# A change to a kernel

A Trainium2 kernel in Tile for eight cores. Each change is traced through the code before it is run; then its result is given, and at the end why.

## The inputs

From the reference program:

~~~python
kernel_name = 'mk_cond_resid_d2_seqx_r2_7f5997'
_drawn_inputs = setup_float32
def setup_float32(seed: int=0):
    np.random.seed(seed)
    _w = jnp.asarray
    def _rec_inputs():
        import jax
        import jax.numpy as jnp
        _rk = jax.random.key(0)
        x = -0.000125 + 0.9999 * jax.random.normal(jax.random.fold_in(_rk, 1), (8, 512, 512), jnp.float32)
        _lenS = 512 - jax.random.randint(jax.random.fold_in(_rk, 7), (8,), 0, max(1, 512 // 4) + 1, jnp.int32)
        _lenS2 = 512 - jax.random.randint(jax.random.fold_in(_rk, 8), (8,), 0, max(1, 512 // 4) + 1, jnp.int32)
        cond_1024 = 0.00513981 + 1.0024 * jax.random.normal(jax.random.fold_in(_rk, 11), (8, 512), jnp.float32)
        return (x, cond_1024)
    x, cond_1024 = _rec_inputs()
    def _L0_cond_setup():
        import jax, jax.numpy as jnp
        import numpy as np
        IN_FEATURES = 512
        OUT_FEATURES = 512
        BATCH = 32
        SEQ = 512
        EPS = 1e-08
        key = jax.random.key(0)
        k1, k2, k3 = jax.random.split(key, 3)
        Efou = jax.random.normal(k1, (BATCH, SEQ, IN_FEATURES), dtype=jnp.float32)
        y = jax.random.normal(k2, (BATCH, IN_FEATURES), dtype=jnp.float32)
        weight = jax.random.normal(k3, (IN_FEATURES, OUT_FEATURES), dtype=jnp.float32)
        return {'Efou': Efou, 'y': y, 'weight': weight}
    _L0_cond_all = _L0_cond_setup()
    _L0_cond_in = {k: v for k, v in _L0_cond_all.items() if k in ('weight',)}
    del _L0_cond_all
    def _L1_cond_setup():
        import jax, jax.numpy as jnp
        import numpy as np
        EPS = 1e-08
        key = jax.random.key(0)
        ks = jax.random.split(key, 8)
        B, S, D, H = (8, 1024, 512, 512)
        scale = 1.0 / np.sqrt(D)
        return {'input_seq': jax.random.normal(ks[0], (B, S, D), dtype=jnp.float32), 'initial_hidden': jax.random.normal(ks[1], (B, H), dtype=jnp.float32), 'W_f': jax.random.normal(ks[2], (H, D), dtype=jnp.float32) * scale, 'b_f': jnp.zeros((H,), dtype=jnp.float32), 'W_i': jax.random.normal(ks[3], (H, D), dtype=jnp.float32) * scale, 'b_i': jnp.zeros((H,), dtype=jnp.float32), 'W_h': jax.random.normal(ks[4], (H, D), dtype=jnp.float32) * scale, 'b_h': jnp.zeros((H,), dtype=jnp.float32)}
    _L1_cond_all = _L1_cond_setup()
    _L1_cond_in = {k: v for k, v in _L1_cond_all.items() if k in ('W_f', 'b_f', 'W_i', 'b_i', 'W_h', 'b_h')}
    del _L1_cond_all
    return {'x': x, 'cond_1024': cond_1024, 'L0_cond_weight': _L0_cond_in['weight'], 'L1_cond_W_f': _L1_cond_in['W_f'], 'L1_cond_b_f': _L1_cond_in['b_f'], 'L1_cond_W_i': _L1_cond_in['W_i'], 'L1_cond_b_i': _L1_cond_in['b_i'], 'L1_cond_W_h': _L1_cond_in['W_h'], 'L1_cond_b_h': _L1_cond_in['b_h']}
def setup_float32(seed=0):
    import zlib
    import numpy as np
    out = dict(_drawn_inputs(seed))
    spreads = {'L1_cond_b_f': (0.0, 0.8), 'L1_cond_b_i': (0.0, 0.8), 'L1_cond_b_h': (0.0, 0.8)}
    factors = {'L1_cond_W_f': 6.228, 'L1_cond_W_i': 7.557, 'L1_cond_W_h': 4.47}
    for name, (base, spread) in spreads.items():
        noise = np.random.default_rng([zlib.crc32(name.encode()), seed]).standard_normal(out[name].shape)
        drawn = base * np.exp(spread * noise) if base else spread * noise
        out[name] = jnp.asarray(drawn.astype(out[name].dtype))
    for name, factor in factors.items():
        out[name] = (out[name] * factor).astype(out[name].dtype)
    return out
def setup_inputs():
    return {k: jnp.asarray(v).astype(jnp.bfloat16) for k, v in setup_float32(0).items()}
~~~

## The kernel

This version passes the check below.

~~~python
import math
from concourse import mybir
import concourse.bass as bass
from concourse.libnrt import (
    PhysicalAddress,
    get_dma_mask_from_physical,
    logical_to_physical_core_id,
)
ACT = mybir.ActivationFunctionType
OP = mybir.AluOpType
ET = mybir.EngineType
BF = mybir.dt.bfloat16
F32 = mybir.dt.float32
F16 = mybir.dt.float16
EPS = 1e-8
P = 128
S = 512
D = 512
HC = 256
NH = D // HC
CORES = 8
NT = D // P
WARM = 5
def input_shard_spec():
    b = ("core_a", "core_b", "hbm")
    gate = (None, ("core_b", "hbm"))
    return {
        "x": (b, None, None),
        "cond_1024": (b, None),
        "L1_cond_W_f": gate,
        "L1_cond_W_i": gate,
        "L1_cond_W_h": gate,
    }
def _target(arm):
    base = arm.logical - arm.logical % CORES
    return [
        logical_to_physical_core_id(base + r, arm.node_id_4, trn_type="TRN2")
        for r in range(CORES)
    ]
def kernel(tc, ins, outs):
    nc = tc.nc
    out = outs[0]
    x, cond, W = ins["x"], ins["cond_1024"], ins["L0_cond_weight"]
    gate_w = [ins["L1_cond_W_f"], ins["L1_cond_W_i"], ins["L1_cond_W_h"]]
    gate_b = [ins["L1_cond_b_f"], ins["L1_cond_b_i"], ins["L1_cond_b_h"]]
    V, A, G, T = nc.vector, nc.scalar, nc.gpsimd, nc.tensor
    with (
        tc.sbuf_pool(name="sb", bufs=1) as sb,
        tc.tile_pool(name="ps", bufs=1, space=bass.MemoryType.PSUM) as ps,
    ):
        def t(name, shape, dt=BF):
            return sb.tile(shape, dt, name=name)
        def bank(tag, bufs):
            def make(name, shape=(P, 512), dt=F32):
                return ps.tile(list(shape), dt, name=name, tag=tag, bufs=bufs)
            return make
        atile, gtile = bank("a", 4), bank("g", 4)
        small = t("small", [4 * NT, P])
        gn = t("gn", [P, 3, NH, P])
        xn = t("xn", [P, 4, D])
        wn = t("wn", [P, 4, D])
        xv = x[0].rearrange("(c p) i -> p c i", p=P)
        wv = W.rearrange("(k p) o -> p k o", p=P)
        pid = nc.sync.partition_id()
        row = pid // 4
        for g in range(3):
            gv = gate_w[g].rearrange("(a t p) q -> p t a q", a=NH, p=P)
            nc.sync.dma_start(out=gn[:, g], in_=gv[:, bass.ds(row, 1)].rearrange("p t a q -> p (t a) q"))
        for c in range(2):
            nc.sync.dma_start(out=xn[:, 2 * c : 2 * c + 2], in_=xv[:, 2 * c : 2 * c + 2])
        nc.scalar.dma_start(out=small[0:NT], in_=cond.rearrange("u (k q) -> (u k) q", q=P))
        for g in range(3):
            nc.scalar.dma_start(out=small[(g + 1) * NT : (g + 2) * NT], in_=gate_b[g].rearrange("(k q) -> k q", q=P))
        for k in range(4):
            nc.sync.dma_start(out=wn[:, k], in_=wv[:, k])
        ident = t("ident", [P, P])
        ones = t("ones", [P, 512])
        epsc = t("epsc", [P, 1], F32)
        epsq = t("epsq", [P, 1], F32)
        cb = t("cb", [P, 4 * NT], F32)
        ys = t("ys", [P, NT], F32)
        mine = [t(f"mine{hh}", [P, 3 * P]) for hh in range(NH)]
        every = [t(f"every{hh}", [P, CORES, 3 * P]) for hh in range(NH)]
        xT = t("xT", [P, 4, S])
        ws = t("ws", [P, 4, D])
        wsq = t("wsq", [P, 4, D])
        dl = t("dl", [P, NT], F32)
        dd = t("dd", [P, NT], F32)
        x1T = t("x1T", [P, 4, S])
        x1m = t("x1m", [P, 2, S])
        dh0 = t("dh0", [P, NT, P])
        big = [[t(f"big{hh}{pr}", [P, CORES, 2, HC]) for pr in range(2)] for hh in range(NH)]
        res = [[t(f"res{hh}{pr}", [P, 2, HC]) for pr in range(2)] for hh in range(NH)]
        H = [
            dict(
                f=t(f"f{n}", [P, S], F32),
                i=t(f"i{n}", [P, S], F32),
                s=t(f"s{n}", [P, S], F32),
                F=t(f"F{n}", [P, S], F32),
                lg=t(f"lg{n}", [P, S], F32),
                lF=t(f"lF{n}", [P, S], F32),
                pre=t(f"pre{n}", [P, S + 1], F32),
                gi=t(f"gi{n}", [P, S]),
                ic=t(f"ic{n}", [P, S]),
                icg=t(f"icg{n}", [P, S]),
                er=t(f"er{n}", [P, S]),
                ep=t(f"ep{n}", [P, S]),
                rn=t(f"rn{n}", [P, S]),
                hid=t(f"hid{n}", [P, S]),
            )
            for n in range(NT)
        ]
        pieces = [(hh, pr) for hh in range(NH) for pr in range(2)]
        with (
            tc.collective(
                replica_groups=[list(range(CORES))],
                shared_outs=[e[:] for e in every] + [big[hh][pr][:] for hh, pr in pieces],
                sems=NH + len(pieces),
            ) as cc,
            tc.manual_schedule(engines={ET.PE, ET.Activation, ET.DVE, ET.Pool}),
        ):
            A.preload_act_table_set("natural_log_exp_and_others")
            G.memset(ident[:], 0.0)
            G.affine_select(out=ident[:], in_=ident[:], compare_op=OP.not_equal, fill=1.0, base=0, pattern=[[-1, P]], channel_multiplier=1)
            V.memset(ones[:], 1.0)
            V.memset(epsc[:], EPS)
            V.memset(epsq[:], EPS * EPS)
            for n in range(NT):
                V.memset(H[n]["pre"][:, 0:1], 0.0)
            warm = gtile("warm")
            def warmup(n):
                for _ in range(n):
                    T.matmul(warm[:], ones[:, 0:P], ones[:], start=True, stop=True)
            warmup(WARM)
            cbp = gtile("cbp", (P, 4 * NT), BF)
            T.transpose(cbp[:], small[:], ident[0 : 4 * NT, 0 : 4 * NT])
            V.tensor_copy(cb[:], cbp[:])
            V.tensor_scalar(ys[:], cbp[:, 0:NT], 1.0 / math.sqrt(D), None, OP.mult)
            for hh in range(NH):
                mp = gtile(f"mp{hh}", (P, 3 * P), BF)
                for g in range(3):
                    T.transpose(mp[:, g * P : (g + 1) * P], gn[:, g, hh], ident[:])
                V.tensor_copy(mine[hh][:], mp[:])
                cc.remote_dma_broadcast_einops(every[hh][:], mine[hh][:], remote_sem=cc.sems[hh], repeat="R p f -> S p R f")
            for hh in range(NH):
                cc.wait_inc(cc.sems[hh], 16, acquire=[every[hh][:]])
            for k in range(4):
                xp = gtile(f"xp{k}", (P, 512), BF)
                for c in range(4):
                    T.transpose(xp[:, c * P : (c + 1) * P], xn[:, c, k * P : (k + 1) * P], ident[:])
                (V.tensor_copy if k % 2 == 0 else A.copy)(xT[:, k, :], xp[:])
            for n in range(NT):
                V.tensor_scalar(dh0[:, n], ident[:], cb[:, n : n + 1], None, OP.mult)
            x1p = [atile(f"x1p{o}") for o in range(4)]
            vps = gtile("vps")
            for k in range(4):
                V.tensor_scalar(ws[:, k], wn[:, k], ys[:, k : k + 1], None, OP.mult)
                if k % 2 == 0:
                    A.activation(wsq[:, k], wn[:, k], ACT.Square, scale=ys[:, k : k + 1])
                else:
                    V.tensor_tensor(wsq[:, k], ws[:, k], ws[:, k], OP.mult)
                for o in range(4):
                    if k == 3 and o == 2:
                        for v in range(4):
                            for q in range(4):
                                T.matmul(vps[:, v : v + 1], wsq[:, q, v * P : (v + 1) * P], ones[:, 0:1], start=(q == 0), stop=(q == 3))
                    T.matmul(x1p[o][:], ws[:, k, o * P : (o + 1) * P], xT[:, k, :], start=(k == 0), stop=(k == 3))
            A.activation(dl[:], vps[:, 0:NT], ACT.Ln, bias=epsc[:])
            A.activation(dd[:], dl[:], ACT.Exp, scale=-0.5)
            for o in (1, 3):
                A.activation(x1m[:, o // 2], x1p[o][:], ACT.Identity, scale=dd[:, o : o + 1])
            for o in range(4):
                if o % 2 == 0:
                    V.scalar_tensor_tensor(x1T[:, o], x1p[o][:], dd[:, o : o + 1], xT[:, o], OP.mult, OP.add)
                else:
                    V.tensor_tensor(x1T[:, o], x1m[:, o // 2], xT[:, o], OP.add)
            def gate(p, g, n, ks):
                hh, ht = divmod(n, 2)
                for k in ks:
                    T.matmul(p[:], every[hh][:, ht * 4 + k, g * P : (g + 1) * P], x1T[:, k], start=(k == 0), stop=(k == 3))
            def bias(g, n):
                return cb[:, (g + 1) * NT + n : (g + 1) * NT + n + 1]
            def sigmoid(p, g, n):
                A.activation(H[n]["fi"[g]][:], p[:], ACT.Sigmoid, bias=bias(g, n))
            def sums(n, eng):
                h = H[n]
                eng.tensor_tensor(h["s"][:], h["f"][:], h["i"][:], OP.add)
                V.scalar_tensor_tensor(h["F"][:], h["i"][:], EPS, h["f"][:], OP.mult, OP.add)
            def logs(n):
                h = H[n]
                A.activation(h["lg"][:], h["s"][:], ACT.Ln, bias=epsc[:])
                A.activation(h["lF"][:], h["F"][:], ACT.Ln, bias=epsq[:])
                V.tensor_tensor_scan(h["pre"][:, 1:], h["lF"][:], h["lg"][:], 0.0, OP.add, OP.subtract)
            def cand(n):
                h = H[n]
                cp = atile(f"cp{n}")
                gate(cp, 2, n, range(4))
                return cp
            def cand_dve(n, cp):
                h = H[n]
                V.scalar_tensor_tensor(h["ic"][:], cp[:], bias(2, n), h["i"][:], OP.add, OP.mult)
            def inv(n):
                h = H[n]
                A.activation(h["gi"][:], h["lg"][:], ACT.Exp, scale=-1.0)
                V.tensor_tensor(h["icg"][:], h["ic"][:], h["gi"][:], OP.mult)
            def decay(n):
                h = H[n]
                A.activation(h["er"][:], h["pre"][:, 0:S], ACT.Exp, scale=-1.0, bias=h["pre"][:, S : S + 1])
                V.tensor_tensor(h["rn"][:], h["icg"][:], h["er"][:], OP.mult)
            def carry(n):
                h = H[n]
                A.activation(h["ep"][:], h["pre"][:, 1:], ACT.Exp)
            def hidden(n, pr):
                h = H[n]
                lo, hi = pr * 2 * P, (pr + 1) * 2 * P
                start = h["hid"][:, lo - 1 : lo] if pr else 0.0
                V.tensor_tensor_scan(h["hid"][:, lo:hi], h["rn"][:, lo:hi], ones[:, lo:hi], start, OP.add, OP.mult)
            def out_piece(hh, pr, eng):
                op = atile(f"op{hh}{pr}", (P, 2, HC))
                for j in range(2):
                    sl = slice((2 * pr + j) * P, (2 * pr + j + 1) * P)
                    for ht in range(2):
                        n = 2 * hh + ht
                        oc = op[:, j, ht * P : (ht + 1) * P]
                        T.matmul(oc, x1T[:, n, sl], ident[:], start=(ht == 0), stop=False)
                        T.matmul(oc, H[n]["ep"][:, sl], dh0[:, n], start=False, stop=False)
                        T.matmul(oc, H[n]["hid"][:, sl], ident[:], start=False, stop=(ht == 1))
                eng(res[hh][pr][:], op[:])
                n = 2 * hh + pr
                for arm in tc.SwitchCoreId([ET.Pool], n=512):
                    if arm.logical % CORES == 0:
                        continue
                    phys = _target(arm)
                    to = PhysicalAddress.from_phys(phys[0], node_id=arm.node_id_4)
                    cc.remote_dma(
                        big[hh][pr][:, arm.logical % CORES],
                        res[hh][pr][:],
                        remote_sem=cc.sems[NH + n],
                        pid=to.pnc,
                        routing_id=to.rid,
                        dma_engine_mask=get_dma_mask_from_physical(int(arm) % 128, phys[0]),
                    )
            A.preload_act_table_set("sigmoid_and_others")
            gp = [gtile(f"gp{n}{g}") for n in range(2) for g in range(2)]
            for k in range(2):
                for m in range(4):
                    gate(gp[m], m % 2, m // 2, [k])
            for n in range(2):
                for g in range(2):
                    gate(gp[2 * n + g], g, n, (2, 3))
            for m in range(4):
                sigmoid(gp[m], m % 2, m // 2)
            sums(0, V)
            sums(1, V)
            cps = [cand(0), cand(1)]
            A.preload_act_table_set("natural_log_exp_and_others")
            cand_dve(0, cps[0])
            logs(0)
            cand_dve(1, cps[1])
            logs(1)
            inv(0)
            decay(0)
            inv(1)
            decay(1)
            carry(0)
            carry(1)
            gq = [gtile(f"gp{n}{g}") for n in (2, 3) for g in range(2)]
            for m in range(4):
                gate(gq[m], m % 2, 2 + m // 2, range(4))
            cps = [cand(2)]
            hidden(0, 0)
            hidden(1, 0)
            out_piece(0, 0, V.tensor_copy)
            cps.append(cand(3))
            hidden(0, 1)
            hidden(1, 1)
            out_piece(0, 1, V.tensor_copy)
            A.preload_act_table_set("sigmoid_and_others")
            for m in range(4):
                sigmoid(gq[m], m % 2, 2 + m // 2)
            sums(2, G)
            sums(3, G)
            A.preload_act_table_set("natural_log_exp_and_others")
            cand_dve(2, cps[0])
            logs(2)
            cand_dve(3, cps[1])
            logs(3)
            inv(2)
            decay(2)
            inv(3)
            decay(3)
            carry(2)
            carry(3)
            hidden(2, 0)
            hidden(3, 0)
            out_piece(1, 0, A.copy)
            hidden(2, 1)
            hidden(3, 1)
            out_piece(1, 1, A.copy)
            for arm in tc.SwitchCoreId([ET.Pool, ET.SP], n=512):
                if arm.logical % CORES:
                    continue
                phys = _target(arm)
                inc = sum(bin(get_dma_mask_from_physical(q, phys[0])).count("1") for q in phys[1:])
                for n, (hh, pr) in enumerate(pieces):
                    view = out[:, pr * 2 * P : (pr + 1) * 2 * P, hh * HC : (hh + 1) * HC].rearrange("b (c p) o -> p b c o", p=P)
                    nc.sync.dma_start(out=view[:, 0], in_=res[hh][pr][:])
                    cc.wait_inc(cc.sems[NH + n], inc, acquire=[big[hh][pr][:]])
                    for c in range(2):
                        nc.sync.dma_start(out=view[:, 1:, c], in_=big[hh][pr][:, 1:, c])
~~~

## The check

Each version is built for the chip and then run in the instruction-level simulator with its race detector on. The run must end, and the outputs must be finite and agree with the reference within bounds. A version can fail by a data race, a semaphore race, a deadlock, NaN or inf, wrong values, a read of memory that it has not written, or a refusal by the build. The simulator fills memory that was never written with NaN and refuses most reads of bytes that still belong to an earlier tile. Tile gives a tile its slot at its first write; tiles of one tag take their slots in the order in which the code first writes them, while other ready work may be reordered; a deadlock over slots is found when the kernel is built.

## Change 1, to the kernel above

~~~diff
--- before.py
+++ after.py
@@ -12,6 +12,7 @@
 BF = mybir.dt.bfloat16
 F32 = mybir.dt.float32
 F16 = mybir.dt.float16
+GATES = ("L1_cond_W_f", "L1_cond_W_i", "L1_cond_W_h")
 EPS = 1e-8
 P = 128
 S = 512
@@ -20,17 +21,10 @@
 NH = D // HC
 CORES = 8
 NT = D // P
-WARM = 5
 def input_shard_spec():
     b = ("core_a", "core_b", "hbm")
-    gate = (None, ("core_b", "hbm"))
-    return {
-        "x": (b, None, None),
-        "cond_1024": (b, None),
-        "L1_cond_W_f": gate,
-        "L1_cond_W_i": gate,
-        "L1_cond_W_h": gate,
-    }
+    gate = (("core_a", "core_b"), "hbm")
+    return {"x": (b, None, None), "cond_1024": (b, None), **{w: gate for w in GATES}}
 def _target(arm):
     base = arm.logical - arm.logical % CORES
     return [
@@ -41,7 +35,7 @@
     nc = tc.nc
     out = outs[0]
     x, cond, W = ins["x"], ins["cond_1024"], ins["L0_cond_weight"]
-    gate_w = [ins["L1_cond_W_f"], ins["L1_cond_W_i"], ins["L1_cond_W_h"]]
+    gate_w = [ins[w] for w in GATES]
     gate_b = [ins["L1_cond_b_f"], ins["L1_cond_b_i"], ins["L1_cond_b_h"]]
     V, A, G, T = nc.vector, nc.scalar, nc.gpsimd, nc.tensor
     with (
@@ -55,32 +49,29 @@
                 return ps.tile(list(shape), dt, name=name, tag=tag, bufs=bufs)
             return make
         atile, gtile = bank("a", 4), bank("g", 4)
-        small = t("small", [4 * NT, P])
-        gn = t("gn", [P, 3, NH, P])
+        crow = t("crow", [NT, P])
+        brow = t("brow", [3 * NT, P])
+        gn = t("gn", [P, 3, 2 * P])
         xn = t("xn", [P, 4, D])
         wn = t("wn", [P, 4, D])
         xv = x[0].rearrange("(c p) i -> p c i", p=P)
         wv = W.rearrange("(k p) o -> p k o", p=P)
-        pid = nc.sync.partition_id()
-        row = pid // 4
+        nc.sync.dma_start(out=xn[:, 0:2], in_=xv[:, 0:2])
+        nc.sync.dma_start(out=crow[:], in_=cond.rearrange("u (k q) -> (u k) q", q=P))
+        nc.sync.dma_start(out=xn[:, 2:4], in_=xv[:, 2:4])
         for g in range(3):
-            gv = gate_w[g].rearrange("(a t p) q -> p t a q", a=NH, p=P)
-            nc.sync.dma_start(out=gn[:, g], in_=gv[:, bass.ds(row, 1)].rearrange("p t a q -> p (t a) q"))
-        for c in range(2):
-            nc.sync.dma_start(out=xn[:, 2 * c : 2 * c + 2], in_=xv[:, 2 * c : 2 * c + 2])
-        nc.scalar.dma_start(out=small[0:NT], in_=cond.rearrange("u (k q) -> (u k) q", q=P))
-        for g in range(3):
-            nc.scalar.dma_start(out=small[(g + 1) * NT : (g + 2) * NT], in_=gate_b[g].rearrange("(k q) -> k q", q=P))
-        for k in range(4):
-            nc.sync.dma_start(out=wn[:, k], in_=wv[:, k])
+            nc.sync.dma_start(out=gn[:, g], in_=gate_w[g][:, :])
+        for ks in (slice(0, 1), slice(1, 2), slice(2, 4)):
+            nc.sync.dma_start(out=wn[:, ks], in_=wv[:, ks])
         ident = t("ident", [P, P])
         ones = t("ones", [P, 512])
         epsc = t("epsc", [P, 1], F32)
         epsq = t("epsq", [P, 1], F32)
-        cb = t("cb", [P, 4 * NT], F32)
+        h0 = t("h0", [P, NT], F32)
+        cb = t("cb", [P, 3 * NT], F32)
         ys = t("ys", [P, NT], F32)
-        mine = [t(f"mine{hh}", [P, 3 * P]) for hh in range(NH)]
-        every = [t(f"every{hh}", [P, CORES, 3 * P]) for hh in range(NH)]
+        mine = [t(f"mine{g}", [P, 2 * P]) for g in range(3)]
+        every = [t(f"every{g}", [P, CORES, 2 * P]) for g in range(3)]
         xT = t("xT", [P, 4, S])
         ws = t("ws", [P, 4, D])
         wsq = t("wsq", [P, 4, D])
@@ -89,8 +80,11 @@
         x1T = t("x1T", [P, 4, S])
         x1m = t("x1m", [P, 2, S])
         dh0 = t("dh0", [P, NT, P])
-        big = [[t(f"big{hh}{pr}", [P, CORES, 2, HC]) for pr in range(2)] for hh in range(NH)]
-        res = [[t(f"res{hh}{pr}", [P, 2, HC]) for pr in range(2)] for hh in range(NH)]
+        pieces = [(hh, st) for hh in range(NH) for st in range(4)]
+        big = [t(f"big{n}", [P, CORES, HC]) for n in range(len(pieces))]
+        res = [t(f"res{n}", [P, HC]) for n in range(len(pieces))]
+        rT = [t(f"rT{hh}", [P, 4, HC]) for hh in range(NH)]
+        tri = t("tri", [P, P])
         H = [
             dict(
                 f=t(f"f{n}", [P, S], F32),
@@ -106,67 +100,78 @@
                 er=t(f"er{n}", [P, S]),
                 ep=t(f"ep{n}", [P, S]),
                 rn=t(f"rn{n}", [P, S]),
-                hid=t(f"hid{n}", [P, S]),
             )
             for n in range(NT)
         ]
-        pieces = [(hh, pr) for hh in range(NH) for pr in range(2)]
         with (
             tc.collective(
                 replica_groups=[list(range(CORES))],
-                shared_outs=[e[:] for e in every] + [big[hh][pr][:] for hh, pr in pieces],
-                sems=NH + len(pieces),
+                shared_outs=[b[:] for b in every + big],
+                sems=3 + len(pieces),
             ) as cc,
             tc.manual_schedule(engines={ET.PE, ET.Activation, ET.DVE, ET.Pool}),
         ):
             A.preload_act_table_set("natural_log_exp_and_others")
             G.memset(ident[:], 0.0)
             G.affine_select(out=ident[:], in_=ident[:], compare_op=OP.not_equal, fill=1.0, base=0, pattern=[[-1, P]], channel_multiplier=1)
+            for g in range(3):
+                G.dma_start(out=brow[g * NT : (g + 1) * NT], in_=gate_b[g].rearrange("(k q) -> k q", q=P))
             V.memset(ones[:], 1.0)
             V.memset(epsc[:], EPS)
             V.memset(epsq[:], EPS * EPS)
             for n in range(NT):
                 V.memset(H[n]["pre"][:, 0:1], 0.0)
+            G.affine_select(out=tri[:], in_=ones[:, 0:P], compare_op=OP.is_ge, fill=0.0, base=0, pattern=[[1, P]], channel_multiplier=-1)
             warm = gtile("warm")
             def warmup(n):
                 for _ in range(n):
                     T.matmul(warm[:], ones[:, 0:P], ones[:], start=True, stop=True)
-            warmup(WARM)
-            cbp = gtile("cbp", (P, 4 * NT), BF)
-            T.transpose(cbp[:], small[:], ident[0 : 4 * NT, 0 : 4 * NT])
-            V.tensor_copy(cb[:], cbp[:])
-            V.tensor_scalar(ys[:], cbp[:, 0:NT], 1.0 / math.sqrt(D), None, OP.mult)
-            for hh in range(NH):
-                mp = gtile(f"mp{hh}", (P, 3 * P), BF)
-                for g in range(3):
-                    T.transpose(mp[:, g * P : (g + 1) * P], gn[:, g, hh], ident[:])
-                V.tensor_copy(mine[hh][:], mp[:])
-                cc.remote_dma_broadcast_einops(every[hh][:], mine[hh][:], remote_sem=cc.sems[hh], repeat="R p f -> S p R f")
-            for hh in range(NH):
-                cc.wait_inc(cc.sems[hh], 16, acquire=[every[hh][:]])
-            for k in range(4):
+            def x_tile(k):
                 xp = gtile(f"xp{k}", (P, 512), BF)
                 for c in range(4):
                     T.transpose(xp[:, c * P : (c + 1) * P], xn[:, c, k * P : (k + 1) * P], ident[:])
                 (V.tensor_copy if k % 2 == 0 else A.copy)(xT[:, k, :], xp[:])
-            for n in range(NT):
-                V.tensor_scalar(dh0[:, n], ident[:], cb[:, n : n + 1], None, OP.mult)
+            def share(g, eng):
+                mp = atile(f"mp{g}", (P, 2 * P), BF)
+                for k in range(2):
+                    T.transpose(mp[:, k * P : (k + 1) * P], gn[:, g, k * P : (k + 1) * P], ident[:])
+                eng(mine[g][:], mp[:])
+                cc.remote_dma_broadcast_einops(every[g][:], mine[g][:], remote_sem=cc.sems[g], repeat="R p f -> S p R f")
+            warmup(7)
+            x_tile(0)
+            ccp = atile("ccp", (P, NT), BF)
+            T.transpose(ccp[:], crow[:], ident[0:NT, 0:NT])
+            V.tensor_scalar(ys[:], ccp[:], 1.0 / math.sqrt(D), None, OP.mult)
+            share(0, A.copy)
+            x_tile(1)
+            share(1, A.copy)
+            share(2, A.copy)
+            for g in range(3):
+                cc.wait_inc(cc.sems[g], 16, acquire=[every[g][:]])
             x1p = [atile(f"x1p{o}") for o in range(4)]
             vps = gtile("vps")
             for k in range(4):
                 V.tensor_scalar(ws[:, k], wn[:, k], ys[:, k : k + 1], None, OP.mult)
-                if k % 2 == 0:
+                if k < 2:
                     A.activation(wsq[:, k], wn[:, k], ACT.Square, scale=ys[:, k : k + 1])
                 else:
                     V.tensor_tensor(wsq[:, k], ws[:, k], ws[:, k], OP.mult)
+                if k == 3:
+                    for v in range(4):
+                        for q in range(4):
+                            T.matmul(vps[:, v : v + 1], wsq[:, q, v * P : (v + 1) * P], ones[:, 0:1], start=(q == 0), stop=(q == 3))
                 for o in range(4):
-                    if k == 3 and o == 2:
-                        for v in range(4):
-                            for q in range(4):
-                                T.matmul(vps[:, v : v + 1], wsq[:, q, v * P : (v + 1) * P], ones[:, 0:1], start=(q == 0), stop=(q == 3))
                     T.matmul(x1p[o][:], ws[:, k, o * P : (o + 1) * P], xT[:, k, :], start=(k == 0), stop=(k == 3))
+                if k < 2:
+                    x_tile(k + 2)
+            cbp = gtile("cbp", (P, 3 * NT), BF)
+            T.transpose(cbp[:], brow[:], ident[0 : 3 * NT, 0 : 3 * NT])
+            V.tensor_copy(h0[:], ccp[:])
+            for n in range(NT):
+                V.tensor_scalar(dh0[:, n], ident[:], h0[:, n : n + 1], None, OP.mult)
             A.activation(dl[:], vps[:, 0:NT], ACT.Ln, bias=epsc[:])
             A.activation(dd[:], dl[:], ACT.Exp, scale=-0.5)
+            V.tensor_copy(cb[:], cbp[:])
             for o in (1, 3):
                 A.activation(x1m[:, o // 2], x1p[o][:], ACT.Identity, scale=dd[:, o : o + 1])
             for o in range(4):
@@ -175,21 +180,27 @@
                 else:
                     V.tensor_tensor(x1T[:, o], x1m[:, o // 2], xT[:, o], OP.add)
             def gate(p, g, n, ks):
-                hh, ht = divmod(n, 2)
                 for k in ks:
-                    T.matmul(p[:], every[hh][:, ht * 4 + k, g * P : (g + 1) * P], x1T[:, k], start=(k == 0), stop=(k == 3))
+                    w = every[g][:, 2 * n + k // 2, (k % 2) * P : (k % 2 + 1) * P]
+                    T.matmul(p[:], w, x1T[:, k], start=(k == 0), stop=(k == 3))
             def bias(g, n):
-                return cb[:, (g + 1) * NT + n : (g + 1) * NT + n + 1]
+                return cb[:, g * NT + n : g * NT + n + 1]
             def sigmoid(p, g, n):
                 A.activation(H[n]["fi"[g]][:], p[:], ACT.Sigmoid, bias=bias(g, n))
-            def sums(n, eng):
-                h = H[n]
-                eng.tensor_tensor(h["s"][:], h["f"][:], h["i"][:], OP.add)
-                V.scalar_tensor_tensor(h["F"][:], h["i"][:], EPS, h["f"][:], OP.mult, OP.add)
-            def logs(n):
-                h = H[n]
-                A.activation(h["lg"][:], h["s"][:], ACT.Ln, bias=epsc[:])
-                A.activation(h["lF"][:], h["F"][:], ACT.Ln, bias=epsq[:])
+            def sums(n, pool=False):
+                h = H[n]
+                if pool:
+                    G.tensor_tensor(h["s"][:], h["f"][:], h["i"][:], OP.add)
+                    V.scalar_tensor_tensor(h["F"][:], h["i"][:], EPS, h["f"][:], OP.mult, OP.add)
+                else:
+                    V.scalar_tensor_tensor(h["s"][:], h["f"][:], EPS, h["i"][:], OP.add, OP.add)
+                    V.scalar_tensor_tensor(h["F"][:], h["s"][:], EPS, h["f"][:], OP.mult, OP.add)
+            def logs(n, pool=False):
+                h = H[n]
+                A.activation(h["lg"][:], h["s"][:], ACT.Ln, bias=epsc[:] if pool else 0.0)
+                A.activation(h["lF"][:], h["F"][:], ACT.Ln, bias=epsq[:] if pool else 0.0)
+            def prefix(n):
+                h = H[n]
                 V.tensor_tensor_scan(h["pre"][:, 1:], h["lF"][:], h["lg"][:], 0.0, OP.add, OP.subtract)
             def cand(n):
                 h = H[n]
@@ -202,109 +213,102 @@
             def inv(n):
                 h = H[n]
                 A.activation(h["gi"][:], h["lg"][:], ACT.Exp, scale=-1.0)
-                V.tensor_tensor(h["icg"][:], h["ic"][:], h["gi"][:], OP.mult)
+                (G if n % 2 == 0 else V).tensor_tensor(h["icg"][:], h["ic"][:], h["gi"][:], OP.mult)
             def decay(n):
                 h = H[n]
                 A.activation(h["er"][:], h["pre"][:, 0:S], ACT.Exp, scale=-1.0, bias=h["pre"][:, S : S + 1])
+            def weigh(n):
+                h = H[n]
                 V.tensor_tensor(h["rn"][:], h["icg"][:], h["er"][:], OP.mult)
             def carry(n):
                 h = H[n]
                 A.activation(h["ep"][:], h["pre"][:, 1:], ACT.Exp)
-            def hidden(n, pr):
-                h = H[n]
-                lo, hi = pr * 2 * P, (pr + 1) * 2 * P
-                start = h["hid"][:, lo - 1 : lo] if pr else 0.0
-                V.tensor_tensor_scan(h["hid"][:, lo:hi], h["rn"][:, lo:hi], ones[:, lo:hi], start, OP.add, OP.mult)
-            def out_piece(hh, pr, eng):
-                op = atile(f"op{hh}{pr}", (P, 2, HC))
-                for j in range(2):
-                    sl = slice((2 * pr + j) * P, (2 * pr + j + 1) * P)
-                    for ht in range(2):
-                        n = 2 * hh + ht
-                        oc = op[:, j, ht * P : (ht + 1) * P]
-                        T.matmul(oc, x1T[:, n, sl], ident[:], start=(ht == 0), stop=False)
-                        T.matmul(oc, H[n]["ep"][:, sl], dh0[:, n], start=False, stop=False)
-                        T.matmul(oc, H[n]["hid"][:, sl], ident[:], start=False, stop=(ht == 1))
-                eng(res[hh][pr][:], op[:])
-                n = 2 * hh + pr
+            def turn(hh, rt, ht):
+                n = 2 * hh + ht
+                for st in range(4):
+                    T.transpose(rt[:, st, ht * P : (ht + 1) * P], H[n]["rn"][:, st * P : (st + 1) * P], ident[:])
+            def out_tile(hh, st):
+                op = atile(f"op{hh}{st}", (P, HC))
+                for ht in range(2):
+                    n = 2 * hh + ht
+                    oc = op[:, ht * P : (ht + 1) * P]
+                    T.matmul(oc, x1T[:, n, st * P : (st + 1) * P], ident[:], start=(ht == 0), stop=False)
+                    T.matmul(oc, H[n]["ep"][:, st * P : (st + 1) * P], dh0[:, n], start=False, stop=False)
+                for k in range(st + 1):
+                    T.matmul(op[:], (tri if k == st else ones)[:, 0:P], rT[hh][:, k], start=False, stop=(k == st))
+                return op
+            def send(n, eng, op):
+                eng(res[n][:], op[:])
                 for arm in tc.SwitchCoreId([ET.Pool], n=512):
                     if arm.logical % CORES == 0:
                         continue
                     phys = _target(arm)
                     to = PhysicalAddress.from_phys(phys[0], node_id=arm.node_id_4)
                     cc.remote_dma(
-                        big[hh][pr][:, arm.logical % CORES],
-                        res[hh][pr][:],
-                        remote_sem=cc.sems[NH + n],
+                        big[n][:, arm.logical % CORES],
+                        res[n][:],
+                        remote_sem=cc.sems[3 + n],
                         pid=to.pnc,
                         routing_id=to.rid,
                         dma_engine_mask=get_dma_mask_from_physical(int(arm) % 128, phys[0]),
                     )
+            def finish(hh, evac, engs):
+                rt = atile(f"rt{hh}", (P, 4, HC), BF)
+                turn(hh, rt, 0)
+                weigh(2 * hh + 1)
+                turn(hh, rt, 1)
+                for pr in range(2):
+                    evac(rT[hh][:, 2 * pr : 2 * pr + 2], rt[:, 2 * pr : 2 * pr + 2])
+                    for st in (2 * pr, 2 * pr + 1):
+                        send(4 * hh + st, engs[st], out_tile(hh, st))
             A.preload_act_table_set("sigmoid_and_others")
-            gp = [gtile(f"gp{n}{g}") for n in range(2) for g in range(2)]
-            for k in range(2):
-                for m in range(4):
-                    gate(gp[m], m % 2, m // 2, [k])
+            def chain(a, b, cps):
+                A.preload_act_table_set("natural_log_exp_and_others")
+                logs(a)
+                logs(b, True)
+                cand_dve(a, cps[0])
+                cand_dve(b, cps[1])
+                prefix(a)
+                prefix(b)
+                inv(a)
+                inv(b)
+                decay(a)
+                decay(b)
+                weigh(a)
+                carry(a)
+                carry(b)
+            gp = [gtile(f"gp{n}{g}") for g in range(2) for n in range(2)]
+            for k in range(4):
+                for n in range(2):
+                    gate(gp[n], 0, n, [k])
             for n in range(2):
-                for g in range(2):
-                    gate(gp[2 * n + g], g, n, (2, 3))
+                gate(gp[2 + n], 1, n, range(4))
             for m in range(4):
-                sigmoid(gp[m], m % 2, m // 2)
-            sums(0, V)
-            sums(1, V)
+                sigmoid(gp[m], m // 2, m % 2)
+            sums(0)
+            sums(1, True)
             cps = [cand(0), cand(1)]
-            A.preload_act_table_set("natural_log_exp_and_others")
-            cand_dve(0, cps[0])
-            logs(0)
-            cand_dve(1, cps[1])
-            logs(1)
-            inv(0)
-            decay(0)
-            inv(1)
-            decay(1)
-            carry(0)
-            carry(1)
+            chain(0, 1, cps)
             gq = [gtile(f"gp{n}{g}") for n in (2, 3) for g in range(2)]
             for m in range(4):
                 gate(gq[m], m % 2, 2 + m // 2, range(4))
             cps = [cand(2)]
-            hidden(0, 0)
-            hidden(1, 0)
-            out_piece(0, 0, V.tensor_copy)
+            finish(0, V.tensor_copy, [V.tensor_copy] * 4)
             cps.append(cand(3))
-            hidden(0, 1)
-            hidden(1, 1)
-            out_piece(0, 1, V.tensor_copy)
             A.preload_act_table_set("sigmoid_and_others")
             for m in range(4):
                 sigmoid(gq[m], m % 2, 2 + m // 2)
-            sums(2, G)
-            sums(3, G)
-            A.preload_act_table_set("natural_log_exp_and_others")
-            cand_dve(2, cps[0])
-            logs(2)
-            cand_dve(3, cps[1])
-            logs(3)
-            inv(2)
-            decay(2)
-            inv(3)
-            decay(3)
-            carry(2)
-            carry(3)
-            hidden(2, 0)
-            hidden(3, 0)
-            out_piece(1, 0, A.copy)
-            hidden(2, 1)
-            hidden(3, 1)
-            out_piece(1, 1, A.copy)
+            sums(2)
+            sums(3, True)
+            chain(2, 3, cps)
+            finish(1, V.tensor_copy, [A.copy, V.tensor_copy, A.copy, V.tensor_copy])
             for arm in tc.SwitchCoreId([ET.Pool, ET.SP], n=512):
                 if arm.logical % CORES:
                     continue
                 phys = _target(arm)
                 inc = sum(bin(get_dma_mask_from_physical(q, phys[0])).count("1") for q in phys[1:])
-                for n, (hh, pr) in enumerate(pieces):
-                    view = out[:, pr * 2 * P : (pr + 1) * 2 * P, hh * HC : (hh + 1) * HC].rearrange("b (c p) o -> p b c o", p=P)
-                    nc.sync.dma_start(out=view[:, 0], in_=res[hh][pr][:])
-                    cc.wait_inc(cc.sems[NH + n], inc, acquire=[big[hh][pr][:]])
-                    for c in range(2):
-                        nc.sync.dma_start(out=view[:, 1:, c], in_=big[hh][pr][:, 1:, c])
+                for n, (hh, st) in enumerate(pieces):
+                    view = out[:, st * P : (st + 1) * P, hh * HC : (hh + 1) * HC].rearrange("b p o -> p b o")
+                    nc.sync.dma_start(out=view[:, 0], in_=res[n][:])
+                    cc.wait_inc(cc.sems[3 + n], inc, acquire=[big[n][:]])
+                    nc.sync.dma_start(out=view[:, 1:], in_=big[n][:, 1:])
~~~

### Trace

1. Hunks in diff order.
- Constants and `input_shard_spec`: gate weights now split by rows over `("core_a","core_b")` and by columns over `hbm`. `WARM` goes.
- Loads: `small` splits into `crow` [4,128] and `brow` [12,128]; `gn` becomes [P,3,256]; `partition_id` goes; x, cond and wn DMAs are regrouped.
- SBUF tiles: new `h0`, `tri`, `rT`; `cb` shrinks to 12 columns; `mine`/`every` are now per gate (3); `big`/`res` are 8 pieces; `hid` goes.
- Collective: `sems=3 + 8`.
- Preamble: Pool loads `brow` and builds `tri`; `x_tile` (tag g) and `share` (tag a) become functions; `ccp` is tag a; x tiles 2 and 3 move inside the k loop; `cbp` (tag g) moves after it, as does `V.tensor_copy(h0[:], ccp[:])`.
- `gate`, `bias`, `sums`, `logs`, `prefix`, `weigh`: new indices and splits.
- Output: `turn`, `out_tile`, `send`, `finish` replace the scan by a triangular matmul; tag a holds `rt`, `op`, `cp`.
- Tail: 8 pieces, indices shifted by 3.

2. Shards. W is 512x512; four row shards by two column shards give [128,256], matching `gn[:, g]` [P,256]. Core r = 2·row+hbm holds row block r//2 and column half r%2. `gate` reads `every[g][:, 2 * n + k // 2, (k % 2) * P : ...]`: n=0,k=0 gives core 0, first half; n=0,k=3 gives core 1, second half; n=3,k=3 gives core 7, second half. `share` transposes each 128x128 block, so the contraction column is on partitions. Indices agree.

3. Semaphores. Three broadcasts use `cc.sems[0..2]`, each waited at 16, one `every` buffer apiece. Results use 3+n, n=0..7, up to 10, inside the 11. The increment `inc` is formed as before, and each piece has one send per core on its own semaphore. No sharing of a semaphore between two pieces.

4. `tri`: the kept condition is col − partition >= 0, so tri[t,s]=1 for s>=t. As stationary operand it gives out[s] = sum over t<=s of rT[t]. For st=3, k=0..2 use `ones` and k=3 uses `tri`. That is the prefix sum. Pool reads `ones` after `V.memset(ones[:], 1.0)`, a tracked dependency.

5. `out_tile` flags. The first matmul (ht=0) has start and clears the bits of the bank; by the Trainium skill's PSUM page, a later matmul without it overwrites where bits are clear, so columns 128-255 start properly at ht=1, then both halves accumulate. `op` is 256 fp32 = 1 KiB; `rt` is 1024 bf16 = 2 KiB, one bank. Pool reads no PSUM: `icg` takes SBUF `ic` and `gi`.

6. Tag g, four slots. First writes: warm, xp0, xp1, xp2, xp3, vps (written only at k==3), cbp, then gp. xp3 may take warm's slot after its matmuls, since warm has no reader waiting elsewhere, and vps and cbp can follow the evacuated xp tiles. No trouble by count.

7. Tag a, four slots. First writes: ccp, mp0, mp1, mp2, then x1p0, x1p1, x1p2, x1p3. Each mp is freed by `eng(mine[g][:], mp[:])` with `A.copy`, before the k loop. When is ccp freed? Its readers are `V.tensor_scalar(ys[:], ccp[:], ...)` early, and `V.tensor_copy(h0[:], ccp[:])`, which stands after the whole k loop. A slot is released only after every accessor, so ccp keeps its slot until that copy.

8. The four x1p tiles are all first written at k=0 and are read only after the loop, by `A.activation(x1m...)` and the `x1T` operations. ccp + x1p0..x1p3 = 5 live tiles in 4 slots. At k=0, x1p0, x1p1, x1p2 take the three slots of the mp tiles, and `T.matmul(x1p[3][:], ws[:, 0, ...], xT[:, 0, :], start=True, ...)` must wait for ccp.

9. Could DVE do the h0 copy early? It depends only on ccp, so data alone would permit it. But the block is under `tc.manual_schedule(engines={ET.PE, ET.Activation, ET.DVE, ET.Pool})`, which names DVE and PE and so keeps their written order. DVE's order from k=0 is: ws0; xT copy of xp2 (from `x_tile(2)`, even k goes to V); ws1; ws2, wsq2; ws3, wsq3; h0 copy. The xp2 copy needs the four transposes into xp2. On PE these follow the k=0 matmuls: `if k < 2: x_tile(k + 2)` stands after the o loop. PE is held at x1p3.

10. The cycle: PE matmul x1p3 (k=0) waits for ccp's slot; that waits for DVE's h0 copy; that is behind DVE's xp2 copy; that waits for PE's xp2 transposes; those are behind the x1p3 matmul. No data value or timing breaks it. Is the slot count perhaps larger? `bank("a", 4), bank("g", 4)` use all 8 banks of PSUM, so no. Could x1p3's slot be another? x1p0..2 are live to the end of the loop, so no. In the earlier kernel `cbp` was tag g and both its readers stood right after the transpose, so this cycle did not exist.

11. Remaining places. `finish(0)`: cp2, rt0, op tiles in order, with V evacuating each op before the next is short; cp3 written after them, fine. In `finish(1)` cp2 and cp3 are read earlier by `cand_dve`. `brow` is written by Pool DMAs before its transpose; `weigh(a)` is in `chain` and `weigh(b)` in `finish` before its `turn`. `F` = s·EPS + f matches with s including EPS. `big` is 8·4 KiB = 32 KiB, as before.

12. Forecast: the one fault found is the fifth live tile in tag a, certain on every schedule that respects the written order of PE and DVE, and met when slots are assigned at build. The build should report a deadlock. The residual doubt is whether DVE's h0 copy could be hoisted despite the manual schedule.

Verdict before the run: it deadlocks (chance of passing: 5 in 100).

### Result

The version deadlocked.

~~~text
concourse.bass_interp.DeadlockException: Deadlock detected!
Tile x1p3_271 (needed by I-278, InstMatmult from kernel.py::164) is waiting for a slot of tag 'a' of pool 'ps' (bufs=4); all of that tag's slots are held by ccp_241, x1p0_268, x1p1_269, x1p2_270.
If the tiles on a line above must be live at the same time, raise bufs= for their tag or give some of them another tag.
Core 0, ins I-280, InstMatmult from kernel.py::132 deadlocked waiting for instruction I-278, InstMatmult from kernel.py::164 to start in instruction I-280
Core 0, ins I-281, InstMatmult from kernel.py::132 deadlocked waiting for instruction I-280, InstMatmult from kernel.py::132 to start in instruction I-281
Core 0, ins I-282, InstMatmult from kernel.py::132 deadlocked waiting for instruction I-280, InstMatmult from kernel.py::132 to start in instruction I-282
Core 0, ins I-284, InstTensorCopy from kernel.py::133 deadlocked waiting for instruction I-283, InstMatmult from kernel.py::132 to complete in instruction I-284
Core 0, ins I-284, InstTensorCopy from kernel.py::133 deadlocked waiting for instruction I-280, InstMatmult from kernel.py::132 to complete in instruction I-284
Core 0, ins I-284, InstTensorCopy from kernel.py::133 deadlocked waiting for instruction I-282, InstMatmult from concourse/ker
~~~

## Trying a fix

Steps 7 to 10 found this: ccp_241, x1p0_268, x1p1_269 and x1p2_270 hold tag a, so I-278 cannot start x1p3_271, and the line-132 transposes and the line-133 copy I-284 queue behind it. The late `V.tensor_copy(h0[:], ccp[:])` must move before the k loop.

~~~diff
--- before.py
+++ after.py
@@ -143,4 +143,5 @@
             T.transpose(ccp[:], crow[:], ident[0:NT, 0:NT])
             V.tensor_scalar(ys[:], ccp[:], 1.0 / math.sqrt(D), None, OP.mult)
+            V.tensor_copy(h0[:], ccp[:])
             share(0, A.copy)
             x_tile(1)
@@ -167,5 +168,4 @@
             cbp = gtile("cbp", (P, 3 * NT), BF)
             T.transpose(cbp[:], brow[:], ident[0 : 3 * NT, 0 : 3 * NT])
-            V.tensor_copy(h0[:], ccp[:])
             for n in range(NT):
                 V.tensor_scalar(dh0[:, n], ident[:], h0[:, n : n + 1], None, OP.mult)
~~~

With both readers of `ccp` right after its transpose, neither needs a k-loop matmul, and the four `x1p` tiles fit the four slots of tag a. Later, `cp2` and `rt0` leave two slots for the `op` tiles, and tag g also drains in order. `h0` has its own SBUF tile, so no space is added. The rest of the large change has not run yet; a numeric or race fault hidden by the build failure is the remaining risk. Chance of passing: 87 in 100.

The patched version passed the check.

The pass confirms that reading `ccp` into `h0` before the k loop removes the deadlock, and that no second fault was hidden behind it in the simulator; the patched version was not run on a chip. The patch cures the fault: it adds no wait and only moves one DVE copy earlier, ahead of the `ws` work. No part of the change is given up. The try says that the copy must move before the k loop, which is stricter than needed: any place ahead of the `xp2` copy in DVE's order would break this cycle.

## Why change 1 failed

The deciding rule is that a tile keeps its slot until its last access has run; the message, which names `ccp_241` among the holders, bears it out, and `tc.manual_schedule` keeps a late reader at its written place. Before the change, `cbp` stood in tag `g` with both its readers directly after the transpose, so the four `x1p` tiles had tag `a` to themselves.

On a chip. The build stops while the instructions are being ordered, so no program exists and nothing reaches a chip.

The trace in hindsight. The forecast was right, and by the real cause. Steps 7 to 10 decided it, and they hold.

Two wordings of the trace are loose. Step 3 gives each piece "one send per core", but core 0 sends none: its arm of `send` is skipped, and `inc` sums over `phys[1:]`. Step 11 says "`F` = s·EPS + f matches with s including EPS". Expanded, the new form is f + EPS·f + EPS·i + EPS², which has an extra EPS·f over the earlier f + EPS·i + EPS². That is 1e-8 of f, below fp32 rounding.

Step 12's doubt, that the `h0` copy could be hoisted, is settled by the deadlock. The pass of the patched version bears out steps 2 to 6 and step 11 in the simulator. The trace named no second fault, and none showed.

To carry over. When a change moves a tile to another tag or moves one of its accesses later, list the tiles of that tag that are live at each first write, each up to its last access. Under a manual schedule, check that no such access stands behind work that waits for the same slot.
